# A change to a kernel

A Trainium2 kernel in raw Bass. Each change is traced through the code before it is run; then its result is given, and at the end why.

## The inputs

The reference program's inputs, by name, type and shape:

~~~text
x: float32 [6250, 512]
src: int32 [100000]
dst: int32 [100000]
L0_gnn_W_self1: float32 [512, 512]
L0_gnn_W_neigh1: float32 [512, 512]
L0_gnn_b1: float32 [512]
L0_gnn_W_self2: float32 [512, 512]
L0_gnn_W_neigh2: float32 [512, 512]
L0_gnn_b2: float32 [512]
L0_ffn_Wg: float32 [512, 8]
L0_ffn_W1: float32 [8, 512, 512]
L0_ffn_b1: float32 [8, 512]
L0_ffn_W2: float32 [8, 512, 512]
L0_ffn_b2: float32 [8, 512]
L0_ffn_gamma: float32 [8, 512]
L0_ffn_beta: float32 [8, 512]
~~~

## The kernel

This version passes the check below. Parts that the changes do not touch are left out, as marked.

~~~python
from contextlib import ExitStack
import numpy as np
import concourse.bass as bass
from concourse import mybir
F32 = mybir.dt.float32
F32R = mybir.dt.float32r
F16 = mybir.dt.float16
BF16 = mybir.dt.bfloat16
I32 = mybir.dt.int32
U32 = mybir.dt.uint32
ALU = mybir.AluOpType
ACT = mybir.ActivationFunctionType
AX = mybir.AxisListType
P = 128
N, D, E = 6250, 512, 100000
NE = 8
KC = D // P
NT = -(-N // P)
# ... lines 19 to 52 left out
LEAST = 2
YT = 2 * NT + LEAST * NE + 1
TQ = YT + 1
LQ = AHEAD + YT + TE
NB = NE * KC
NCH = NB // 2
SCAN0 = 4
SPLIT0 = SCAN0 + NCH + 4
assert SPLIT0 + NCH <= NT - 3
def start_of(g):
    return min(g * P, LAST)
def build(nc, x, src, dst, w_self1, w_neigh1, b1, w_self2, w_neigh2, b2, Wg, W1, eb1, W2, eb2, gamma, beta, out):
    xn_d = nc.dram_tensor("xn_scratch", (N, 2 * D), F16, kind="Internal").ap()
    h1_d = nc.dram_tensor("h1_scratch", (N, 2 * D), F16, kind="Internal").ap()
    xn2_d = nc.dram_tensor("xn2_scratch", (N, D), F32, kind="Internal").ap()
    gate_d = nc.dram_tensor("gate_scratch", (N, NE), F32, kind="Internal").ap()
    wsplit_d = nc.dram_tensor("expert_weights_scratch", (NCH, P, 2, 2, 2 * D), F16, kind="Internal").ap()
    wmax_d = nc.dram_tensor("weight_bounds_scratch", (P, 3), F32, kind="Internal").ap()
    with ExitStack() as ctx:
        def sem(name):
            return ctx.enter_context(nc.semaphore(name))
        def sbc(c, name, shape, dt=F32):
            return c.enter_context(nc.sbuf_tensor(name, shape, dt))
        def sb(name, shape, dt=F32):
            return sbc(ctx, name, shape, dt)
# ... lines 78 to 83 left out
        srcT = sb("srcT", [P, ETP], I32)
# ... lines 85 to 91 left out
        up_col = sb("up_col", [P, 2], F16)
# ... lines 93 to 96 left out
        bound_e = sb("bound_e", [P, 1], I32)
        inv2 = sb("inv2", [P, 1])
        sc2 = sb("sc2", [P, 1])
        sc2_e = sb("sc2_e", [P, 1], I32)
        re2 = sb("re2", [P, 1])
        rsel = sb("rsel", [2, 2])
        rseli = sb("rseli", [2, 2], I32)
        tab_tile = sb("tab_tile", [1, NT], I32)
# ... lines 105 to 111 stand in the diff
        idcode = sb("idcode", [P, NT])
        id_two = sb("id_two", [P, 2, 2], F32R)
        nobody = sb("nobody", [P, NT])
        tri = sb("tri", [P, NE, NE])
        lstq = sb("lstq", [P, LQ], I32)
        validq = sb("validq", [P, LQ])
        b1T = sb("b1T", [P, NE, KC])
# ... lines 119 to 124 left out
        wts_all = sb("wts", [P, 4, 2, KC, D], F32R)
        wts = [wts_all[:, 2 * i:2 * i + 2] for i in range(2)]
        wts_e = wts_all[:, 0:2].rearrange("p r h k n -> p r (h k n)").bitcast(F16).rearrange(
            "p r (c h m b n) -> p r c h m b n", c=2, h=2, m=2, b=2)
        store_all = sb("store_all", [P, 32, D])
        rows, w_raw = store_all[:, 0:SLOTS].bitcast(F16), store_all[:, 24:32].rearrange("p (m k) n -> p m k n", m=2)
        bias_all = sb("bias", [2, 2, D], F32R)
        bias = [bias_all[:, i, :] for i in range(2)]
        wg_s = sb("wg_s", [P, KC, NE])
# ... lines 134 to 136 left out
        with ExitStack() as c1:
            ln_in = [store_all[:, i * LN_ROWS:(i + 1) * LN_ROWS] for i in range(LN_IN)]
            ln_out = [store_all[:, LN_IN * LN_ROWS:(LN_IN + 1) * LN_ROWS].bitcast(F16) if i < 1 else
                      sbc(c1, f"ln_out{i}", [P, LN_ROWS, 2 * D], F16)[:] for i in range(LN_BUF)]
# ... lines 141 to 145 left out
            ed_i = sbc(c1, "ed_i", [EP, 2, EB, P], I32)
# ... lines 147 to 149 left out
            tid_i = sbc(c1, "tid_i", [EP, EB], I32)
            tid = sbc(c1, "tid", [EP, EB])
            thr_i = sbc(c1, "thr_i", [P, NT], I32)
# ... lines 153 to 155 left out
            iota_i = sbc(c1, "iota_i", [P, P], I32)
# ... lines 157 to 183 left out
            col_i = sbc(c1, "col_i", [P, COLS], I32)
            part_i = sbc(c1, "part_i", [P, 1], I32)
            part = sbc(c1, "part", [P, 1])
            ecol_i = sbc(c1, "ecol_i", [P, NE, NE], I32)
            erow_i = sbc(c1, "erow_i", [P, NE, NE], I32)
            ecol = sbc(c1, "ecol", [P, NE, NE])
            erow = sbc(c1, "erow", [P, NE, NE])
        with ExitStack() as c2:
            of_experts = sbc(c2, "of_experts", [P, 6 * 1024])
            sel = sbc(c2, "sel", [P, 2 * ST + 1, P], F16)
            sel_n = sbc(c2, "sel_n", [P, 2, P], F16)
            pair = of_experts[:, 0:D].bitcast(F16)
            agg_s = of_experts[:, 2 * D:3 * D]
            self_t = of_experts[:, D:2 * D].bitcast(F16)
            aT = sbc(c2, "aT", [P, 2, KC, P], F32R)
            sT = sbc(c2, "sT", [P, 2, KC, P], F32R)
# ... lines 200 to 203 left out
            w_halves = store_all[:, SLOTS:SLOTS + 4].rearrange("p a d -> p (a d)").bitcast(F16).rearrange(
# ... lines 205 to 207 left out
            scan_max = sbc(c2, "scan_max", [P, NCH, 2])
            scan_min = sbc(c2, "scan_min", [P, NCH, 2])
# ... lines 210 to 213 left out
            w_mask = sbc(c2, "w_mask", [P, 3], I32)
# ... lines 215 to 219 left out
            xT = w_raw[:, 1, 2].rearrange("p (k n) -> p k n", k=KC)
# ... lines 221 to 238 left out
            place_i = sbc(c2, "place_i", [P, 2], I32)
            row_i = sbc(c2, "row_i", [P, 2], I32)
            row_f = sbc(c2, "row_f", [P, 2])
            col_f = sbc(c2, "col_f", [P, 2])
            tq_i = sbc(c2, "tq_i", [1, TQ], I32)
            tq = sbc(c2, "tq", [1, TQ])
            ebase_i = sbc(c2, "ebase_i", [P, NE], I32)
            ebase = sbc(c2, "ebase", [P, NE])
        with ExitStack() as c3:
            m_x2, m_y2 = store_all[:, 13:15], store_all[:, 15:17]
            m_h, m_yb, m_n, m_ng = (store_all[:, i] for i in range(4))
# ... lines 250 to 256 stand in the diff
            m_r = sbc(c3, "m_r", [P, 1])
            m_rg = sbc(c3, "m_rg", [P, 1])
            m_b = sbc(c3, "m_b", [P, 1])
            m_g = sbc(c3, "m_g", [P, 2 * NE])
            m_gs = sbc(c3, "m_gs", [P, 1])
            idx_x = sbc(c3, "idx_x", [P, 2], I32)
            idx_g = sbc(c3, "idx_g", [P, 2], I32)
            idx_s = sbc(c3, "idx_s", [P, 2], I32)
            nrow = sbc(c3, "nrow", [P, NE])
            valid = sbc(c3, "valid", [P, NE, TE])
            ntile = sbc(c3, "ntile", [P, NE])
            t_tri = sbc(c3, "t_tri", [P, NE, NE])
            tcum = sbc(c3, "tcum", [P, NE])
            t_odd = sbc(c3, "t_odd", [1, 1], I32)
            t_cmp = sbc(c3, "t_cmp", [1, TQ, NE])
            t_e = sbc(c3, "t_e", [1, TQ])
            lst_d = sbc(c3, "lst_d", [P, NE, TE])
            lst_0 = sbc(c3, "lst_0", [P, NE])
            lall = sbc(c3, "lall", [P, NE, TE + 1])
            lst_v = sbc(c3, "lst_v", [P, NE, TE])
            lst = sbc(c3, "lst", [P, NE, TE], I32)
            gap, gexp, gsum, g0, g1 = (store_all[:, 18, i * NT:(i + 1) * NT] for i in range(5))
            gm, gm1 = (store_all[:, 19 + i, 0:NT * NE].rearrange("p (n e) -> p n e", e=NE) for i in range(2))
        ps = ctx.enter_context(nc.psum_tensor("ps", [P, 8, 512], F32))
# ... lines 281 to 289 left out
        mxT_p, mh_p, mhT_p, my_p = (ps[:, i, :] for i in range(4))
# ... lines 291 to 311 left out
        s_wraw = sem("s_wraw")
        s_wh = sem("s_wh")
        s_wl = sem("s_wl")
# ... lines 315 to 334 left out
        s_cnt = sem("s_cnt")
        M = {n: sem(f"m_{n}") for n in ("xT xHi xLo h hc hT hr hHi hLo y yb bst mv std r rg b norm gam out "
# ... lines 337 to 342 left out
        TAB_DONE = 36
        BOUNDED = 5
        SCALED = BOUNDED + 8
# ... lines 346 to 351 stand in the diff
        STORED = 16 * (NT + 1)
        CNT_DONE = 13
        ENDS = CNT_DONE - 3
        LISTED = 2 * NE + 2
        block = ctx.enter_context(nc.Block())
        def value(eng, cell, top):
            return eng.value_load(cell, min_val=0, max_val=top)
        def all_tiles(eng):
# ... lines 360 to 365 stand in the diff
                act.activation(wts[par][:, m, 0], w_raw[:, m], ACT.Copy).then_inc(s_whi, 1)
        def weights_lo(dve, n, par):
            for m in range(2):
                dve.wait_ge(s_whi, n * 2 + m + 1)
                dve.tensor_tensor(wts[par][:, m, 1], w_raw[:, m], wts[par][:, m, 0].bitcast(F32),
                                  ALU.subtract).then_inc(s_wlo, 1)
# ... lines 372 to 375 left out
        def all_xn(eng):
            for i in range(LN_BUF):
                eng.wait_ge(s_xn[i], 16 * (len(range(i, LN_CH, LN_BUF)) + (i == (LN_CH - 1) % LN_BUF)))
        def biases(dve):
# ... lines 380 to 386 left out
            dve.tensor_tensor(bias_all[:], bias_t[:], bias_raw[:], ALU.add).then_inc(s_bstep, 1)
# ... lines 388 to 391 left out
        def alone(eng, semaphore, v):
            eng.wait_ge(semaphore, v)
            eng.sem_inc(s_passed, 1)
        def within(v, top):
            return v if isinstance(v, int) else v.with_bounds(min_val=0, max_val=top)
        def layer(eng, l, hooks, step=None, ahead=0, opening=None, tail=None, loop_end=None, early=(), between={},
                  drain=None):
            head = HEAD[l]
            def cell(t, i):
                return t[0:1, i:i + 1] if isinstance(i, int) else t[0:1, bass.ds(i, 1)]
            def tiles_of(g):
                packed = value(eng, cell(tab_tile, g), ET * PACK + ET)
                return within(packed // PACK, ET), within(packed % PACK, ET)
            def tile(g, p, more={}, base=0):
                steps = step and not (isinstance(g, int) and g + ahead >= NT)
                if ahead:
                    e0, n = tiles_of(g)
                    with eng.If_lt(eng.to_reg(0), eng.to_reg(n)):
                        step(ST, g, p, value(eng, cell(tab_extra, g), NT * ET), within(e0 + ST, ETP - 1))
# ... lines 411 to 422 left out
                if ahead:
                    with eng.If_lt(eng.to_reg(0), eng.to_reg(n)):
                        x0 = value(eng, cell(tab_extra, g), NT * ET)
                        with eng.If_lt(eng.to_reg(1), eng.to_reg(n)):
                            with eng.Fori(1, n) as j:
                                step(ST, g, p, x0 + j, within(e0 + ST + j, ETP - 1))
                        loop_end(x0 + n)
                elif step:
                    with eng.If_lt(eng.to_reg(0), eng.to_reg(m)):
# ... lines 432 to 477 left out
        def _(sp):
# ... lines 479 to 561 left out
            sp.wait_ge(s_cnt, CNT_DONE)
# ... lines 563 to 573 left out
        def _(pool):
# ... lines 575 to 609 left out
            for l, rows_d in ((0, xn_d), (1, h1_d)):
# ... lines 611 to 615 left out
                for t in range(TT):
# ... lines 617 to 622 left out
                    pool.indirect_dma_start(
                        rows[:, t % SLOTS, :], None, rows_d,
                        bass.IndirectOffsetOnAxis(ap=srcT[:, t:t + 1], axis=0)).then_inc(s_rows[t % FLY], 16)
            def column(q):
                return lstq[:, q + AHEAD:q + AHEAD + 1] if isinstance(q, int) else lstq[:, bass.ds(q + AHEAD, 1)]
            def next_rows(q, half, landed):
                if landed is not None:
                    alone(pool, M["x"][half], landed)
                pool.tensor_copy(idx_x[:, half:half + 1], column(q)).then_inc(M["idx"], 1)
            def next_gates(q, half, landed):
                if landed is not None:
                    alone(pool, M["g"][half], landed)
                pool.tensor_copy(idx_g[:, half:half + 1], column(q)).then_inc(M["idxg"], 1)
            def next_places(q, half):
                pool.tensor_copy(idx_s[:, half:half + 1], column(q)).then_inc(M["idxs"], 1)
            def gather_x(q, half):
                if not (isinstance(q, int) and q < 2):
                    alone(pool, M["xT"], q - 1)
                alone(pool, M["idx"], q + 1)
                pool.indirect_dma_start(m_x2[:, half], None, xn2_d,
                                        bass.IndirectOffsetOnAxis(ap=idx_x[:, half:half + 1], axis=0)) \
                    .then_inc(M["x"][half], 16)
            def gather_gates(q, half):
                if not (isinstance(q, int) and q < 2):
                    alone(pool, M["gs"], q - 1)
                alone(pool, M["idxg"], q + 1)
                pool.indirect_dma_start(m_g[:, half * NE:(half + 1) * NE], None, gate_d,
                                        bass.IndirectOffsetOnAxis(ap=idx_g[:, half:half + 1], axis=0)) \
                    .then_inc(M["g"][half], 16)
            def scatter(q, half):
                if not (isinstance(q, int) and q == 0):
                    alone(pool, M["scat"], 16 * q)
                alone(pool, M["idxs"], q + 1)
                alone(pool, M["out"], q + 2)
                pool.indirect_dma_start(out, bass.IndirectOffsetOnAxis(ap=idx_s[:, half:half + 1], axis=0), m_y2[:, half], None,
# ... lines 658 to 670 stand in the diff
            next_rows(0, 0, None)
            gather_x(0, 0)
            next_rows(1, 1, None)
            gather_x(1, 1)
            pool.wait_ge(s_cnt, ENDS)
            places_of = [value(pool, tab_tiles[0:1, e:e + 1], YT - 1) + AHEAD for e in range(1, NE)]
            pool.wait_ge(s_lst, 3)
            for e, c in zip(range(1, NE), places_of):
                pool.wait_ge(s_lst, 2 * e + 1)
                pool.tensor_copy(lstq[:, bass.ds(c, TE)], lst[:, e, :]).then_inc(s_lst, 1)
                pool.wait_ge(s_lst, 2 * e + 2)
                pool.tensor_copy(validq[:, bass.ds(c, TE)], valid[:, e, :]).then_inc(s_lst, 1)
            own = pool.value_load(tab_end[0:1, 1:2], min_val=2 * NT, max_val=YT - 3)
            pool.wait_ge(s_lst, LISTED - 1)
            pool.tensor_copy(lstq[:, bass.ds(own + AHEAD, 1)], lstq[:, bass.ds(own + (AHEAD - 1), 1)]).then_inc(s_lst, 1)
            pool.wait_ge(s_lst, LISTED)
            next_rows(2, 0, 16)
            next_gates(0, 0, None)
            gather_x(2, 0)
            next_rows(3, 1, 16)
            pool.wait_ge(s_cnt, CNT_DONE)
            qT = all_tiles(pool)
            pool.wait_ge(s_gate_st, 48)
            for q in range(4):
                tile_m(q, q % 2, q // 2)
            with pool.Fori(2, within(qT // 2, YT // 2)) as q2:
# ... lines 697 to 702 stand in the diff
            alone(pool, M["scat"], 16 * (qe + 2))
            for half in range(2):
                alone(pool, M["x"][half], (qe + 6 - 2 * half) // 2 * 16)
        @block.scalar
        def _(act):
# ... lines 708 to 710 left out
            for j, lst in enumerate((src, dst)):
# ... lines 712 to 724 left out
            def ln_norm(c):
# ... lines 726 to 728 left out
                pn = slice(0, P if c < LN_CH - 1 else LN_LEFT)
# ... lines 730 to 744 left out
            for l in range(2):
                S = L[l]
                all_xn(act)
# ... lines 748 to 753 stand in the diff
                own, res_d, res = ((xn_d, h1_d, pair), (h1_d, out, x2_t))[l]
                act.dma_start(self_t[:], rows_at(own, 0)).then_inc(S["self"], 16)
                if l == 0:
# ... lines 757 to 760 left out
                def load_self(n, p):
                    if isinstance(n, int) and n >= NT:
                        return
                    alone(act, S["selfT"], n)
                    alone(act, S["self"], n * 16)
                    act.dma_start(self_t[:], rows_at(own, n)).then_inc(S["self"], 16)
                def load_x(n, p):
                    if not (isinstance(n, int) and n == 0):
                        alone(act, S["res"], n)
                        alone(act, S["xt"], n * 16)
                    act.dma_start(x_t, rows_at(x, n)).then_inc(S["xt"], 16)
                def store_res(n, p):
                    alone(act, S["res"], n + 1)
                    if not (isinstance(n, int) and n == 0):
                        alone(act, S["store"], n * 16)
                    for r in own_rows(n):
                        act.dma_start(rows_at(res_d, n)[r], res[r]).then_inc(S["store"], 16)
                def store_norm(n, p):
                    alone(act, S["xn2"], n + 1)
                    if not (isinstance(n, int) and n == 0):
                        alone(act, S["xst"], n * 16)
                    for r in own_rows(n):
                        act.dma_start(rows_at(xn2_d, n)[r], xn2_t[r]).then_inc(S["xst"], 16)
# ... lines 784 to 798 stand in the diff
                def load_bounds(c, p):
                    act.wait_ge(s_wmove, 16)
                    act.dma_start(of_experts[:, 3 * D:3 * D + 3 * P],
                                  wmax_d.rearrange("(a p) c -> a (p c)", a=1).to_broadcast([P, P * 3])).then_inc(s_wmove, 16)
                def store_split(c, p):
                    alone(act, s_wl, c + 3)
                    for h in range(2):
                        act.dma_start(wsplit_d[bass.ds(c, 1), :, h].rearrange("a p m n -> (a p) m n"),
                                      w_halves[:, h]).then_inc(s_wst, 16)
                def evac(g, p):
# ... lines 809 to 815 left out
                    act.activation(agg_s[:], agg_p[p], ACT.Identity,
                                   scale=by[:, g:g + 1] if isinstance(g, int) else
                                   by[:, bass.ds(g, 1)]).then_inc(S["evac"], 1)
# ... lines 819 to 826 left out
                def relu(n, p):
                    act.wait_ge(S["dense"], n + 1)
                    act.wait_ge(S["store"], n * 16)
                    act.activation(pair[:, 0:D], dense_p[l][p], ACT.Relu, scale=sc2[:, 0:1])
                    act.activation(h_t[:], dense_p[l][p], ACT.Relu, scale=sc2[:, 0:1]).then_inc(S["relu"], 1)
                def expert_hi(c, p):
                    alone(act, s_wraw, c * 32 + (NCH + 1) * 32)
# ... lines 834 to 869 left out
                if l == 0:
                    hooks[17] = [(relu, 1)]
                else:
# ... lines 873 to 880 stand in the diff
                act.wait_ge(M["h"], q)
                act.activation(m_xT[:, 0].rearrange("p k n -> p (k n)"), mxT_p, ACT.Identity, scale=UP).then_inc(M["xHi"], 1)
            def h_copy(q):
# ... lines 884 to 886 left out
            def h_relu(q, e):
                act.wait_ge(M["hT"], q + 1)
                act.wait_ge(M["hLo"], q)
                for k in range(KC):
                    bias = b1T[:, e, k:k + 1] if isinstance(e, int) else \
# ... lines 892 to 901 stand in the diff
                act.activation(m_std[:], m_mv[:, 1:2], ACT.Sqrt, bias=eps_col[:, 0:1],
                               scale=1.0).then_inc(M["std"], 1)
            def m_norm(q):
                act.wait_ge(M["b"], q + 1)
                act.wait_ge(M["gam"], q)
                act.activation(m_n, m_yb, ACT.Identity, bias=m_b[:, 0:1],
                               scale=m_rg[:, 0:1]).then_inc(M["norm"], 1)
            def expert_of_last(q):
                cell = tab_use[0:1, q:q + 1] if isinstance(q, int) else tab_use[0:1, bass.ds(q, 1)]
                return within(value(act, cell, (PACK + 1) * NE) % PACK, NE - 1)
            act.wait_ge(s_gate, 1)
# ... lines 913 to 940 stand in the diff
            def didv(ins, wait=False):
                kv[0] += 1
                ins.then_inc(s_constv, 1)
# ... lines 944 to 950 left out
            didv(dve.tensor_scalar(rsel[:, 1:2], rseli[:, 1:2], -2.0, 3.0, ALU.mult, ALU.add))
# ... lines 952 to 954 left out
            didv(dve.tensor_scalar(thr_hi[:], thr_lo[:], float(P), None, ALU.add))
# ... lines 956 to 966 left out
            didv(dve.tensor_scalar(idcode[:], thr[:], part[:, 0:1], -float(MID), ALU.add, ALU.add), wait=True)
# ... lines 968 to 980 left out
            def ln_stats(c):
                dve.wait_ge(s_ln_in[c % LN_IN], 16 * (c // LN_IN + 1 + (c == LN_CH - 1)))
                pn = slice(0, P if c < LN_CH - 1 else LN_LEFT)
# ... lines 984 to 1001 left out
            def ln_low(c):
                dve.wait_ge(s_ln_n, c + 1)
                pn = slice(0, P if c < LN_CH - 1 else LN_LEFT)
# ... lines 1005 to 1056 left out
            def tables2():
# ... lines 1058 to 1073 left out
                t(dve.scalar_tensor_tensor(out=tab_tile[:], in0=f_row[:], scalar=float(PACK), in1=n_row[:, 0:NT],
                                           op0=ALU.mult, op1=ALU.add), wait=False)
# ... lines 1076 to 1078 left out
                t(dve.tensor_tensor(ahead[:], tiles, over_b(b_first), ALU.subtract), wait=False)
                t(dve.scalar_tensor_tensor(out=base[:], in0=iota[0:EP, 0:NT], scalar=float(ST * PACK), in1=b_extra,
                                           op0=ALU.mult, op1=ALU.add))
                t(dve.tensor_scalar(in_win[:], ahead[:], 1.0, float(ST), ALU.add, ALU.min), wait=False)
                t(dve.tensor_scalar(in_more[:], ahead[:], float(1 - ST), 0.0, ALU.add, ALU.max))
                t(dve.tensor_tensor(in_more[:], in_more[:], over_b(b_more), ALU.min))
                t(dve.scalar_tensor_tensor(out=in_win[:], in0=in_win[:], scalar=float(PACK), in1=in_more[:],
                                           op0=ALU.mult, op1=ALU.add))
                t(dve.tensor_tensor(in_win[:], in_win[:], over_b(base[:]), ALU.add))
# ... lines 1088 to 1122 left out
            dve.sem_inc(s_wl, 2)
            dve.sem_inc(s_scan, 2)
            for l in range(2):
                S = L[l]
                all_xn(dve)
# ... lines 1128 to 1133 stand in the diff
                    dve.wait_ge(s_constv, CONSTV + 1)
                    dve.wait_ge(L[0]["rdeg"], NT)
                    dve.tensor_scalar(rdeg2[:], rdeg[:], re2[:, 0:1], None, ALU.mult).then_inc(s_rdeg2, 1)
                    dve.tensor_copy(run[:], ebase[:]).then_inc(s_constv, 1)
                    dve.wait_ge(s_constv, CONSTV + 3)
                def tile_iota(g, p):
                    dve.tensor_scalar(nodes_p[l][:, p, :], iota[:], start_col[:, g:g + 1] if isinstance(g, int) else
                                      start_col[:, bass.ds(g, 1)], None, ALU.add).then_inc(S["iota"], 1)
# ... lines 1142 to 1144 left out
                def selections(k, g, p, x, t):
# ... lines 1146 to 1155 left out
                    dve.tensor_tensor(
                        sel[:, s:s + w, :], nodes_p[l][:, p, :].unsqueeze(1).to_broadcast([P, w, P]),
                        dstT[:, bass.ds(t, w)].unsqueeze(2).to_broadcast([P, w, P]), ALU.is_equal) \
                        .then_inc(S["sel"] if k < ST else S["selx"], 1)
                def loop_end(x1):
                    alone(dve, S["selx"], x1)
# ... lines 1162 to 1168 left out
                def count(g, p):
# ... lines 1170 to 1172 left out
                    with nc.allow_low_precision(reason="whole numbers from 0 to ST are exact in float16"):
                        dve.tensor_reduce(out=sel_n[:, p, :], in_=sel[:, p * ST:(p + 1) * ST, :].rearrange("p k n -> p n k"),
                                          axis=AX.X, op=ALU.add).then_inc(S["seln"], 1)
                def over_degree(g, p):
                    dve.wait_ge(S["rdeg0"], g + 1)
                    dve.reciprocal(rdeg[:, g:g + 1] if isinstance(g, int) else rdeg[:, bass.ds(g, 1)],
                                   deg_m[:]).then_inc(S["rdeg"], 1)
                def low_half(n, p):
                    dve.wait_ge(S["relu"], n + 1)
                    dve.tensor_tensor(pair[:, D:2 * D], h_t[:], pair[:, 0:D], ALU.subtract).then_inc(S["res"], 1)
                def self_lo(n, p):
                    dve.wait_ge(S["selfHi"], n + 1)
                    dve.tensor_tensor(sT[:, 1].rearrange("p k n -> p (k n)"), sT_p,
                                      sT[:, 0].rearrange("p k n -> p (k n)").bitcast(F32),
                                      ALU.subtract).then_inc(S["selfLo"], 1)
                def agg_lo(n, p):
                    dve.wait_ge(S["aggHi"], n + 1)
                    dve.tensor_tensor(aT[:, 1].rearrange("p k n -> p (k n)"), aT_p,
                                      aT[:, 0].rearrange("p k n -> p (k n)").bitcast(F32),
                                      ALU.subtract).then_inc(S["aggLo"], 1)
                def scan(c, p):
                    alone(dve, s_wraw, c * 32 + 32)
                    for t, op in ((scan_max, ALU.max), (scan_min, ALU.min)):
                        i = dve.tensor_reduce(out=t[:, bass.ds(c, 1), :].rearrange("p a m -> p (a m)"), in_=raw_chunk[p],
                                              axis=AX.X, op=op)
                    i.then_inc(s_scan, 1)
                def own_bounds(c, p):
                    dve.wait_ge(s_scan, NCH + 2)
# ... lines 1201 to 1231 left out
                def expert_lo(c, p):
# ... lines 1233 to 1236 left out
                    i.then_inc(s_wl, 1)
                def residual(n, p):
# ... lines 1239 to 1242 left out
                    dve.scalar_tensor_tensor(out=x2_t[:], in0=dense_p[l][p], scalar=0.0, in1=x_t, op0=ALU.max,
                                             op1=ALU.add).then_inc(S["res"], 1)
# ... lines 1245 to 1270 left out
                def numbers(n, p):
# ... lines 1272 to 1274 left out
                    dve.tensor_scalar(of_node(n), ix8[:, 0:2], col_of(nobody, n), None, ALU.add).then_inc(S["e01"], 1)
# ... lines 1276 to 1281 left out
                def places(n, p):
# ... lines 1283 to 1288 left out
                    if isinstance(n, int) and n < 2:
                        dve.tensor_scalar(out_v[:], other_p, -1.0, float(P), ALU.mult, ALU.add).then_inc(s_pick, 1)
                def others(n, p):
                    dve.wait_ge(S["mask"], n + 1)
                    dve.tensor_tensor(out_s[:], mask[:, 0, :], mask[:, 1, :], ALU.add).then_inc(S["both"], 1)
                    if isinstance(n, int) and n < 2:
                        dve.sem_inc(s_pick, 1)
                        dve.wait_ge(S["both"], n + 1)
                        dve.tensor_scalar(out_m[:, n, :], out_s[:].bitcast(F32), -1.0, 1.0, ALU.mult, ALU.add).then_inc(s_pick, 1)
                def spares(n, p):
                    if isinstance(n, int) and n < 2:
# ... lines 1300 to 1302 left out
                        dve.tensor_scalar(out_r[:], out_w[:], -1.0, None, ALU.add).then_inc(s_pick, 1)
# ... lines 1304 to 1308 left out
                def positions(n, p):
                    dve.wait_ge(S["prod"], n + 1)
                    dve.tensor_reduce(out=place[:], in_=prod[:].rearrange("p j a e -> p j (a e)"), axis=AX.X, op=ALU.add).then_inc(S["place"], 1)
                    dve.tensor_tensor(run[:], run[:], pre_p[:, NE:2 * NE], ALU.add).then_inc(S["run"], 1)
# ... lines 1313 to 1321 left out
                def column(n, p):
                    dve.wait_ge(S["place"], n * PLACE + 4)
                    dve.tensor_tensor(col_f[:], place[:], row_f[:], ALU.subtract).then_inc(S["place"], 1)
# ... lines 1325 to 1337 left out
                def gate_gap():
                    dve.wait_ge(S["e01"], NT)
                    dve.tensor_tensor(gap, top2[:, 1, :], top2[:, 0, :], ALU.subtract).then_inc(s_gate, 1)
# ... lines 1341 to 1392 left out
                layer(dve, l, hooks, selections, ahead=1, loop_end=loop_end,
                      early=() if l else ((SCAN0, NCH, {14: [scan]}), (SPLIT0, NCH, {12: [expert_lo]})),
                      between={} if l else {0: {13: [other_weights]}, SCAN0 + NCH: {9: [own_bounds]}, SCAN0 + NCH + 2: {9: [weight_scales]}},
                      drain=drain if l else None)
            kc = [0]
            def cstep(ins):
                kc[0] += 1
                ins.then_inc(s_cnt, 1)
                dve.wait_ge(s_cnt, kc[0])
            def x_lo(q):
                dve.wait_ge(M["xHi"], q + 1)
                dve.scalar_tensor_tensor(out=m_xT[:, 1].rearrange("p k n -> p (k n)"), in0=mxT_p, scalar=UP,
                                         in1=m_xT[:, 0].rearrange("p k n -> p (k n)"), op0=ALU.mult,
                                         op1=ALU.subtract).then_inc(M["xLo"], 1)
# ... lines 1407 to 1410 left out
            cstep(dve.tensor_tensor(nrow[:], run[:], ebase[:], ALU.subtract))
# ... lines 1412 to 1415 left out
            pstep(dve.tensor_tensor(lst_0[:], lall[:, :, 1], lall[:, :, 0], ALU.subtract))
            pstep(dve.tensor_tensor(lst_0[:], lst_0[:], valid[:, :, 0], ALU.mult))
            pstep(dve.tensor_tensor(lall[:, :, 1], lst_0[:], lall[:, :, 0], ALU.add))
            def lists(es, out):
                pstep(dve.tensor_tensor(lst_d[:, es], lall[:, es, 1:TE + 1], lall[:, es, 0:TE], ALU.subtract))
                pstep(dve.tensor_tensor(lst_v[:, es], lst_d[:, es], valid[:, es], ALU.mult))
                return dve.scalar_tensor_tensor(out=out, in0=lst_v[:, es], scalar=float(MID), in1=lall[:, es, 0:TE],
                                                op0=ALU.add, op1=ALU.add)
            lists(0, lstq[:, AHEAD:AHEAD + TE]).then_inc(s_lst, 1)
            dve.tensor_copy(validq[:, AHEAD:AHEAD + TE], valid[:, 0, :]).then_inc(s_lst, 1)
            cstep(dve.tensor_reduce(out=ntile[:], in_=valid[0:P], axis=AX.X, op=ALU.add))
            cstep(dve.tensor_scalar(ntile[:], ntile[:], float(LEAST), None, ALU.max))
            cstep(dve.tensor_tensor(t_tri[:], tri[:], over_e(ntile[:]), ALU.mult))
            cstep(dve.tensor_reduce(out=tcum[:], in_=t_tri[:], axis=AX.X, op=ALU.add))
            dve.tensor_copy(tab_end[:, 1:2], tcum[0:1, NE - 1:NE])
            cstep(dve.tensor_copy(t_odd[:], tcum[0:1, NE - 1:NE]))
            cstep(dve.tensor_scalar(t_odd[:], t_odd[:], 1, None, ALU.bitwise_and))
# ... lines 1433 to 1438 stand in the diff
            gates()
            x_lo(0)
            cstep(dve.tensor_tensor(t_cmp[:], tq[:].unsqueeze(2).to_broadcast([1, TQ, NE]), over_q(tcum[0:1, :]),
                                    ALU.is_ge))
            cstep(dve.tensor_reduce(out=t_e[:], in_=t_cmp[:], axis=AX.X, op=ALU.add))
            dve.tensor_scalar(tab_use[:, 0:1], t_e[:, 0:1], float(PACK), None, ALU.mult)
            cstep(dve.scalar_tensor_tensor(out=tab_use[:, 1:TQ], in0=t_e[:, 1:TQ], scalar=float(PACK),
                                           in1=t_e[:, 0:TQ - 1], op0=ALU.mult, op1=ALU.add))
# ... lines 1447 to 1456 stand in the diff
                dve.scalar_tensor_tensor(out=m_yb, in0=my_p, scalar=y_sc[:, 0:1], in1=of_expert(0, e),
                                         op0=ALU.mult, op1=ALU.add).then_inc(M["yb"], 1)
            def m_stats(q):
                alone(dve, M["yb"], q + 1)
                dve.bn_stats(m_bst[:], m_yb).then_inc(M["bst"], 1)
            def m_moments(q):
                alone(dve, M["bst"], q + 1)
                dve.bn_aggr(m_mv[:], m_bst[:]).then_inc(M["mv"], 1)
            def m_gate(q, e, half, landed):
                alone(dve, M["g"][half], landed)
                dve.tensor_tensor(m_gs[:], m_g[:, bass.ds(half * NE + e, 1)],
                                  validq[:, q + AHEAD:q + AHEAD + 1] if isinstance(q, int) else
                                  validq[:, bass.ds(q + AHEAD, 1)], ALU.mult).then_inc(M["gs"], 1)
            def m_scales(q):
                dve.wait_ge(M["std"], q + 1)
                dve.reciprocal(m_r[:], m_std[:]).then_inc(M["r"], 1)
                dve.wait_ge(M["r"], q + 1)
                dve.wait_ge(M["gs"], q + 1)
                dve.tensor_tensor(m_rg[:], m_r[:], m_gs[:], ALU.mult).then_inc(M["rg"], 1)
                dve.wait_ge(M["rg"], q + 1)
                dve.scalar_tensor_tensor(out=m_b[:], in0=m_mv[:, 0:1], scalar=-1.0, in1=m_rg[:],
                                         op0=ALU.mult, op1=ALU.mult).then_inc(M["b"], 1)
            def times_gamma(q, e):
                dve.wait_ge(M["norm"], q + 1)
                dve.tensor_tensor(m_ng, m_n, of_expert(1, e), ALU.mult).then_inc(M["gam"], 1)
            def plus_beta(q, e, sent=None):
                alone(dve, M["gam"], q + 1)
                if not (isinstance(q, int) and q < 2):
                    dve.wait_ge(M["scat"], (q - 1 if sent is None else sent) * 16)
                dve.scalar_tensor_tensor(out=of_half(m_y2, q), in0=of_expert(2, e), scalar=m_gs[:, 0:1], in1=m_ng,
                                         op0=ALU.mult, op1=ALU.add).then_inc(M["out"], 1)
            def expert_before(q):
                cell = tab_use[0:1, q:q + 1] if isinstance(q, int) else tab_use[0:1, bass.ds(q, 1)]
                return within(value(dve, cell, (PACK + 1) * NE) % PACK, NE - 1)
# ... lines 1491 to 1530 stand in the diff
            pe.wait_ge(s_tab, 11)
            pe.transpose(ps[0:NT, 4, 0:EP], first_c[:], ident[0:EP, 0:EP])
            pe.transpose(ps[0:NT, 4, P:P + EP], end_c[:], ident[0:EP, 0:EP]).then_inc(s_tabT, 1)
# ... lines 1534 to 1564 left out
            for l in range(2):
# ... lines 1566 to 1571 left out
                def sums(k, g, p, x, t):
                    if k == ST:
                        pe.wait_ge(S["selx"], x + 1)
                        alone(pe, S["arr"], t + 1)
                    elif k % SELW == 0:
                        pe.wait_ge(S["sel"], g * NSEL + (k // SELW + 1))
                        alone(pe, S["arr"], t + min(SELW, ST - k))
# ... lines 1579 to 1675 left out
                hooks = {2 * k: [(dense(k), 1)] for k in range(2 * KC)}
# ... lines 1677 to 1683 left out
                def drain(z):
# ... lines 1685 to 1688 left out
                    for k in range(1, 2 * KC):
# ... lines 1690 to 1700 left out
            def x_t_m(q, half, landed):
                pe.wait_ge(M["x"][half], landed)
                pe.wait_ge(M["xLo"], q)
                for k in range(KC):
                    i = pe.transpose(mxT_p[:, k * P:(k + 1) * P], m_x2[:, half, k * P:(k + 1) * P], ident[:])
                i.then_inc(M["xT"], 1)
            def product_m(out_ap, w, lhs):
                for k in range(KC):
                    for a, b in ((0, 0), (1, 0), (0, 1)):
                        i = pe.matmul(out_ap, lhs[:, a, k, :], w(b, k), start=k == 0 and (a, b) == (0, 0),
                                      stop=k == KC - 1 and (a, b) == (0, 1))
                return i
            def mm1(q, w):
                pe.wait_ge(M["hc"], q)
                pe.wait_ge(M["xLo"], q + 1)
                product_m(mh_p, w(0), m_xT).then_inc(M["h"], 1)
            def h_t_m(q):
                pe.wait_ge(M["hc"], q + 1)
                pe.wait_ge(M["hr"], q)
# ... lines 1720 to 1729 stand in the diff
                return lambda m: lambda h, k: wts_e[:, bass.ds(e % 2, 1), k // 2, h, m, k % 2, :].rearrange("p r n -> p (r n)")
            def experts_of(q):
                cell = tab_use[0:1, q:q + 1] if isinstance(q, int) else tab_use[0:1, bass.ds(q, 1)]
                packed = value(pe, cell, (PACK + 1) * NE)
                return within(packed // PACK, NE), within(packed % PACK, NE - 1)
# ... lines 1735 to 1748 stand in the diff
            qT = all_tiles(pe)
            with pe.Fori(1, within(qT // 2, YT // 2)) as q2:
# ... lines 1751 to 1759 stand in the diff
    import concourse.bacc as bacc
    from concourse.bass_utils import run_bass_kernel_spmd
    nc = bacc.Bacc("TRN2", target_bir_lowering=False, num_devices=1)
# ... lines 1763 to 1771 left out
~~~

## The check

Each version is built for the chip and then run in the instruction-level simulator with its race detector on. The run must end, and the outputs must be finite and agree with the reference within bounds. A version can fail by a data race, a semaphore race, a deadlock, NaN or inf, wrong values, a read of memory that it has not written, or a refusal by the build. The simulator fills memory that was never written with NaN and refuses most reads of bytes that still belong to an earlier tile.

## Change 1, to the kernel above

~~~diff
--- before.py
+++ after.py
@@ -105,7 +105,7 @@
         tab_need = sb("tab_need", [1, ET // BATCH], I32)
         tab_extra = sb("tab_extra", [1, NT + 1], I32)
         tab_tiles = sb("tab_tiles", [1, NE + 1], I32)
-        tab_end = sb("tab_end", [1, 3], I32)
+        tab_end = sb("tab_end", [1, 4], I32)
         tab_use = sb("tab_use", [1, TQ], I32)
         rank0 = sb("rank0", [P, NE, TE])
         iota_c = sb("iota_c", [P, COLS])
@@ -250,7 +250,7 @@
             m_hr = store_all[:, 6].rearrange("p (k n) -> p k n", k=KC)
             gbb = store_all[:, 7:13].rearrange("p (r i) d -> p r i d", r=2)
             m_xT = sbc(c3, "m_xT", [P, 2, KC, P], F16)
-            m_hT = sbc(c3, "m_hT", [P, 2, KC, P], F16)
+            m_hT = sbc(c3, "m_hT", [P, 2, 2, KC, P], F16)
             m_bst = sbc(c3, "m_bst", [P, 6])
             m_mv = sbc(c3, "m_mv", [P, 2])
             m_std = sbc(c3, "m_std", [P, 1])
@@ -346,6 +346,7 @@
         NEED_DONE = 34
         EXPERT = 16 * (4 + 3)
         SPLIT_DONE = 32 * NCH + 1
+        RAW_DONE = 32 * (2 * NCH + 1)
         SCANNED = SCALED + 7
         SCALED_W = SCANNED + 12
         GATED = 8
@@ -360,6 +361,8 @@
             return eng.value_load(tab_tiles[0:1, NE:NE + 1], min_val=2 * NT, max_val=YT - 2)
         def last_but_one(eng):
             return eng.value_load(tab_end[0:1, 0:1], min_val=2 * NT - 2, max_val=YT - 4)
+        def third_last(eng):
+            return eng.value_load(tab_end[0:1, 2:3], min_val=2 * NT - 3, max_val=YT - 5)
         def weights_hi(act, n, par):
             act.wait_ge(s_raw, n * 32 + 32)
             for m in range(2):
@@ -658,13 +661,15 @@
                                         compute_op=ALU.add).then_inc(M["scat"], 16)
             def tile_m(q, half, pair):
                 gather_x(q + 3, 1 - half)
-                gather_gates(q, half)
+                if not isinstance(q, int) or q >= 1:
+                    gather_gates(q - 1, 1 - half)
                 next_rows(q + 4, half, pair * 16 + 32)
+                if not isinstance(q, int) or q >= 3:
+                    scatter(q - 3, 1 - half)
+                if not isinstance(q, int) or q >= 1:
+                    next_gates(q, half, None if isinstance(q, int) and q < 2 else pair * 16)
                 if not isinstance(q, int) or q >= 2:
-                    scatter(q - 2, half)
-                next_gates(q + 1, 1 - half, None if isinstance(q, int) and q == 0 else pair * 16 + half * 16)
-                if not isinstance(q, int) or q >= 1:
-                    next_places(q - 1, 1 - half)
+                    next_places(q - 2, half)
             pool.wait_ge(L[1]["store"], STORED)
             pool.wait_ge(L[1]["xst"], STORED)
             pool.wait_ge(s_lst, 2)
@@ -697,6 +702,9 @@
                 for half in range(2):
                     tile_m(q2 * 2 + half, half, q2)
             qe = last_but_one(pool)
+            gather_gates(qe + 1, 1)
+            scatter(third_last(pool), 1)
+            next_places(qe, 0)
             scatter(qe, 0)
             next_places(qe + 1, 1)
             scatter(qe + 1, 1)
@@ -748,6 +756,7 @@
                 if l == 1:
                     act.wait_ge(L[0]["store"], STORED)
                     act.wait_ge(L[0]["selfT"], NT)
+                    act.wait_ge(s_wraw, RAW_DONE)
                 else:
                     act.wait_ge(s_wset, 1)
                     act.wait_ge(s_boundP, 1)
@@ -784,15 +793,17 @@
                 def load_raw(c, p):
                     for m, w in enumerate((W1, W2)):
                         act.dma_start(raw_chunk[p][:, m].rearrange("p (b n) -> p b n", b=2),
-                                      w.rearrange("e (c b p) n -> (e c) p b n", b=2, p=P)[bass.ds(c, 1)]
+                                      w.rearrange("e (c b p) n -> (e c) p b n", b=2, p=P)[slice(c, c + 1) if isinstance(c, int) else bass.ds(within(c, NCH - 1), 1)]
                                       .rearrange("a p b n -> (a p) b n")).then_inc(s_wraw, 16)
                 def load_scan(c, p):
                     alone(act, s_scan, c + 1)
                     load_raw(c, p)
-                def load_split(c, p):
+                def load_first(c, p):
                     act.wait_ge(s_bound, SCANNED + 1)
-                    alone(act, s_wl, c + 1)
-                    load_raw(c, p)
+                    load_raw(0, 1 - p)
+                def load_next(c, p):
+                    alone(act, s_wl, c + 2)
+                    load_raw((c + 1) % NCH, 1 - p)
                 def store_bounds(c, p):
                     act.wait_ge(s_bound, SCANNED)
                     act.dma_start(wmax_d[:, :], w_abs3[:]).then_inc(s_wmove, 16)
@@ -873,8 +884,8 @@
                     hooks.update({4: [(sqrt2, 2)], 6: [(norm2, 2)], 8: [(store_norm, 2)], 10: [(xT_copy, 2)], 3: [(load_x, 1)]})
                 layer(act, l, hooks, early=() if l else
                       ((SCAN0, NCH, {4: [load_scan]}),
-                       (SPLIT0, NCH, {4: [load_split], 11: [expert_hi], 14: [store_split]})),
-                      between={SCAN0 + NCH: {12: [store_bounds]}, SCAN0 + NCH + 1: {12: [load_bounds]}},
+                       (SPLIT0, NCH, {2: [load_next], 11: [expert_hi], 14: [store_split]})),
+                      between={SCAN0 + NCH: {12: [store_bounds]}, SCAN0 + NCH + 1: {12: [load_bounds]}, SPLIT0 - 1: {4: [load_first]}},
                       drain=drain if l else None)
             def x_hi(q):
                 act.wait_ge(M["xT"], q + 1)
@@ -892,10 +903,11 @@
                         b1T[:, bass.ds(e, 1), k:k + 1].rearrange("p a k -> p (a k)")
                     i = act.activation(m_hr[:, k, :], mhT_p[:, k * P:(k + 1) * P], ACT.Relu, bias=bias)
                 i.then_inc(M["hr"], 1)
-            def h_hi(q):
+            def h_hi(q, half):
                 act.wait_ge(M["hr"], q + 1)
-                act.wait_ge(M["y"], q + 1)
-                act.activation(m_hT[:, 0].rearrange("p k n -> p (k n)"), m_hr[:].rearrange("p k n -> p (k n)"),
+                if not isinstance(q, int) or q >= 1:
+                    act.wait_ge(M["y"], q)
+                act.activation(m_hT[:, half, 0].rearrange("p k n -> p (k n)"), m_hr[:].rearrange("p k n -> p (k n)"),
                                ACT.Copy).then_inc(M["hHi"], 1)
             def m_sqrt(q):
                 act.wait_ge(M["mv"], q + 1)
@@ -913,28 +925,30 @@
             act.activation(gexp, gap, ACT.Exp).then_inc(s_gate, 1)
             act.wait_ge(s_b1P, 2)
             x_hi(0)
-            def tile_m(q):
+            def tile_m(q, half):
                 if not isinstance(q, int) or q >= 1:
                     h_relu(q - 1, 0 if isinstance(q, int) and q <= LEAST else expert_of_last(q))
-                    h_hi(q - 1)
-                if not isinstance(q, int) or q >= 2:
-                    m_sqrt(q - 2)
+                    h_hi(q - 1, 1 - half)
+                if not isinstance(q, int) or q >= 3:
+                    m_sqrt(q - 3)
                 h_copy(q)
-                if not isinstance(q, int) or q >= 2:
-                    m_norm(q - 2)
                 x_hi(q + 1)
-            for q in range(3):
-                tile_m(q)
-            act.wait_ge(s_cnt, CNT_DONE)
+                if not isinstance(q, int) or q >= 3:
+                    m_norm(q - 3)
+            for q in range(4):
+                if q == 3:
+                    act.wait_ge(s_cnt, CNT_DONE)
+                tile_m(q, q % 2)
             qT = all_tiles(act)
-            with act.Fori(3, qT) as q:
-                tile_m(q)
+            with act.Fori(2, within(qT // 2, YT // 2)) as q2:
+                for half in range(2):
+                    tile_m(q2 * 2 + half, half)
             qe = last_but_one(act)
             h_relu(qe + 1, expert_of_last(qe + 2))
-            h_hi(qe + 1)
-            for i in range(2):
-                m_sqrt(qe + i)
-                m_norm(qe + i)
+            h_hi(qe + 1, 1)
+            for q in (third_last(act), qe, qe + 1):
+                m_sqrt(q)
+                m_norm(q)
         @block.vector
         def _(dve):
             kv = [0]
@@ -1128,6 +1142,7 @@
                 if l == 1:
                     dve.wait_ge(L[0]["store"], STORED)
                     dve.wait_ge(s_wst, SPLIT_DONE)
+                    dve.wait_ge(s_wraw, RAW_DONE)
                     dve.wait_ge(s_const, CONST + 2)
                     dve.tensor_copy(ebase[:], ebase_i[:]).then_inc(s_constv, 1)
                     dve.tensor_copy(tq[:], tq_i[:]).then_inc(s_constv, 1)
@@ -1433,6 +1448,7 @@
             cstep(dve.tensor_scalar(tcum[0:1, NE - 1:NE], t_odd[:], tcum[0:1, NE - 1:NE], None, ALU.add))
             dve.tensor_copy(tab_tiles[:, 1:NE + 1], tcum[0:1, :])
             dve.tensor_scalar(tab_end[:, 2:3], tcum[0:1, NE - 1:NE], -3.0, None, ALU.add)
+            dve.tensor_scalar(tab_end[:, 3:4], tcum[0:1, NE - 1:NE], -4.0, None, ALU.add)
             cstep(dve.tensor_scalar(tab_end[:, 0:1], tcum[0:1, NE - 1:NE], -2.0, None, ALU.add))
             pstep(lists(slice(1, NE), lst[:, 1:NE, :]))
             dve.sem_inc(s_lst, 1)
@@ -1447,10 +1463,10 @@
             assert kc[0] == CNT_DONE
             def of_expert(i, e):
                 return gbb[:, bass.ds(e % 2, 1), i, :].rearrange("p a d -> p (a d)")
-            def h_lo(q):
+            def h_lo(q, half):
                 dve.wait_ge(M["hHi"], q + 1)
-                dve.tensor_tensor(m_hT[:, 1].rearrange("p k n -> p (k n)"), m_hr[:].rearrange("p k n -> p (k n)"),
-                                  m_hT[:, 0].rearrange("p k n -> p (k n)"), ALU.subtract).then_inc(M["hLo"], 1)
+                dve.tensor_tensor(m_hT[:, half, 1].rearrange("p k n -> p (k n)"), m_hr[:].rearrange("p k n -> p (k n)"),
+                                  m_hT[:, half, 0].rearrange("p k n -> p (k n)"), ALU.subtract).then_inc(M["hLo"], 1)
             def add_b2(q, e):
                 dve.wait_ge(M["y"], q + 2)
                 dve.wait_ge(M["norm"], q)
@@ -1491,40 +1507,40 @@
             dve.sem_inc(M["out"], 1)
             qT = all_tiles(dve)
             def tile_m(q, half, pair):
-                two = not isinstance(q, int) or q >= 2
-                if two:
-                    e = expert_before(q - 1)
-                    add_b2(q - 2, e)
-                    m_stats(q - 2)
-                    m_gate(q - 2, e, half, pair * 16)
-                    m_moments(q - 2)
+                three = not isinstance(q, int) or q >= 3
+                if three:
+                    e = expert_before(q - 2)
+                    add_b2(q - 3, e)
+                    m_stats(q - 3)
+                    m_gate(q - 3, e, 1 - half, pair * 16 if half else within((pair - 1) * 16, 16 * YT))
+                    m_moments(q - 3)
                 if not isinstance(q, int) or q >= 1:
-                    h_lo(q - 1)
-                if two:
-                    m_scales(q - 2)
-                    times_gamma(q - 2, e)
+                    h_lo(q - 1, 1 - half)
+                if three:
+                    m_scales(q - 3)
                 x_lo(q + 1)
-                if two:
-                    plus_beta(q - 2, e)
+                if three:
+                    times_gamma(q - 3, e)
+                    plus_beta(q - 3, e)
             for q in range(4):
                 tile_m(q, q % 2, q // 2)
             with dve.Fori(2, within(qT // 2, YT // 2)) as q2:
                 for half in range(2):
                     tile_m(q2 * 2 + half, half, q2)
             qe = last_but_one(dve)
-            sent = dve.value_load(tab_end[0:1, 2:3], min_val=2 * NT - 3, max_val=YT - 5)
-            for i in range(2):
-                q = qe + i
+            third = third_last(dve)
+            sent = dve.value_load(tab_end[0:1, 3:4], min_val=2 * NT - 4, max_val=YT - 6)
+            for i, q in enumerate((third, qe, qe + 1)):
                 e = expert_before(q + 1)
                 add_b2(q, e)
                 m_stats(q)
-                m_gate(q, e, i, qe // 2 * 16 + 16)
+                m_gate(q, e, (i + 1) % 2, qe // 2 * 16 + (16 if i else 0))
                 m_moments(q)
                 if i == 0:
-                    h_lo(qe + 1)
+                    h_lo(qe + 1, 1)
                 m_scales(q)
                 times_gamma(q, e)
-                plus_beta(q, e, sent + i)
+                plus_beta(q, e, sent + i if i else sent)
         @block.tensor
         def _(pe):
             pe.wait_ge(s_const, CONST)
@@ -1720,10 +1736,10 @@
                 for k in range(KC):
                     i = pe.transpose(mhT_p[:, k * P:(k + 1) * P], m_h[:, k * P:(k + 1) * P], ident[:])
                 i.then_inc(M["hT"], 1)
-            def mm2(q, w):
+            def mm2(q, w, half):
                 pe.wait_ge(M["yb"], q)
                 pe.wait_ge(M["hLo"], q + 1)
-                product_m(my_p, w(1), m_hT).then_inc(M["y"], 1)
+                product_m(my_p, w(1), m_hT[:, half]).then_inc(M["y"], 1)
             def weights_of(e):
                 if isinstance(e, int):
                     return lambda m: lambda h, k: wts_e[:, e % 2, k // 2, h, m, k % 2, :]
@@ -1735,14 +1751,14 @@
             pe.sem_inc(M["y"], 1)
             x_t_m(0, 0, 16)
             def tile_m(q, half, pair):
-                e, e_before = (0, 0) if isinstance(q, int) and q < LEAST else experts_of(q)
+                e = 0 if isinstance(q, int) and q < LEAST else experts_of(q)[0]
                 if not isinstance(q, int) or q >= 1:
                     h_t_m(q - 1)
                 pe.wait_ge(s_wset, e + 3)
                 mm1(q, weights_of(e))
                 x_t_m(q + 1, 1 - half, pair * 16 + (16 + half * 16))
-                if not isinstance(q, int) or q >= 1:
-                    mm2(q - 1, weights_of(e_before))
+                if not isinstance(q, int) or q >= 2:
+                    mm2(q - 2, weights_of(experts_of(q - 1)[1]), half)
             for q in range(2):
                 tile_m(q, q, 0)
             pe.wait_ge(s_cnt, CNT_DONE)
@@ -1751,9 +1767,10 @@
                 for half in range(2):
                     tile_m(q2 * 2 + half, half, q2)
             ql = last_but_one(pe) + 1
-            w = weights_of(experts_of(ql)[0])
+            e, e_before = experts_of(ql)
             h_t_m(ql)
-            mm2(ql, w)
+            mm2(ql - 1, weights_of(e_before), 0)
+            mm2(ql, weights_of(e), 1)
 _INS = ['x', 'src', 'dst', 'L0_gnn_W_self1', 'L0_gnn_W_neigh1', 'L0_gnn_b1', 'L0_gnn_W_self2', 'L0_gnn_W_neigh2',
         'L0_gnn_b2', 'L0_ffn_Wg', 'L0_ffn_W1', 'L0_ffn_b1', 'L0_ffn_W2', 'L0_ffn_b2', 'L0_ffn_gamma', 'L0_ffn_beta']
 def kernel(**inputs):
~~~

### Trace

1. The diff in order.
 - `tab_end` goes to 4 cells, and `m_hT` gains a leading half axis (2048 to 4096 bytes per partition).
 - `RAW_DONE = 32*(2*NCH+1)` is new. `third_last` reads `tab_end[2]`.
 - Pool `tile_m`: gates for q-1, scatter q-3, `next_gates(q)`, places q-2, and a longer tail.
 - ACT and DVE wait for `RAW_DONE` before layer 1.
 - ACT: `load_split` becomes `load_first` and `load_next`, touching `raw_chunk`, `s_wraw` and `s_wl`.
 - ACT: `h_hi` takes a half and a looser `M["y"]` wait; `m_sqrt` and `m_norm` lag 3; the loop is paired.
 - DVE: `tab_end[3]` is written, `h_lo` takes a half, `add_b2` to `plus_beta` lag 3, and the tail has three tiles.
 - PE: `mm2` lags 2 and takes a half.

2. `m_hT` reuse. PE pre-increments `M["y"]` by 1, so `mm2(q)` brings it to q+2. `h_hi(q)` waits for y>=q, which is `mm2(q-2)`, the last reader of that half. For q=1 it waits for 1, the initial value, on an unused half. `h_lo(q)` waits for hHi q+1, so it inherits that order. `m_hr` is protected by `act.wait_ge(M["hLo"], q)` in `h_relu`. Halves: PE tile q uses `half` for q-2, and ACT and DVE use `1 - half` for q-1. They agree.

3. Experts. `tab_use[q]` packs expert(q)*PACK + expert(q-1). PE uses `experts_of(q - 1)[1]` = expert(q-2). DVE `expert_before(q-2)` gives expert(q-3). ACT at q=3 reads `expert_of_last(3)`, now behind `act.wait_ge(s_cnt, CNT_DONE)`. PE's first register tile is q=2, after its own s_cnt wait. All match.

4. Pool. Tile 1 issues gates 0 (idxg>=1), then `next_gates(1,1,None)` makes idxg 2. Tile 2 issues gates 1 and rewrites `idx_g[0]` after g[0]>=16. Tile 3 scatters 0 with idxs>=1 and out>=2. For a middle q, gates q-1 need gs>=q-2, from `m_gate(q-3)` in DVE tile q, which needs gates q-3 from Pool tile q-2. No cycle. `next_places(q-2)` rewrites the slot of scatter q-4, and `scatter(q-3)` has just waited for scat>=16(q-3).

5. DVE gate counts. At q=3, half=1, pair=1: tile 0 needs g[0]>=16, and pair*16=16. At q=4, pair=2: tile 1 needs g[1]>=16, and (2-1)*16=16. Tail: tile qT-3 waits for (qT-2)/2*16 on half 1; tiles qT-2 and qT-1 wait for qT/2*16 on halves 0 and 1. These are exact.

6. Tail. With qT=100: Pool issues gates 99 (gs>=98, which is `m_gate(97)`), scatter 97, places 98, scatter 98, places 99, scatter 99. `sent`=96, and `plus_beta(97)` needs scat>=96*16. The next two need 97*16 and 98*16. PE runs `mm2(98)` on half 0 and `mm2(99)` on half 1, with yb>=98 from `add_b2(97)`. ACT's y>=99 for `h_hi(99)` is met by `mm2(97)`. The chain ends.

7. Could the steady loop deadlock? DVE tile q needs y>=q-1 (PE tile q-1), hHi(q-1) and std(q-3), both before ACT's `h_copy(q)`. Then `x_lo(q+1)` needs xHi, issued before `m_norm(q-3)`. Next `times_gamma` waits for the norm. This order is consistent. If expert loads into `gbb` gate `s_wset`, an expert with exactly two tiles would hold PE before `x_t_m(q+1)` while `plus_beta(q-3)` sits after `x_lo(q+1)`. The SP lines are left out. On average 12500/8 rows give about 13 tiles per expert, so the case is unlikely here.

8. Small buffers. `add_b2(q)` waits for norm>=q, protecting `m_yb`, `m_b` and `m_rg`; `m_norm` waits for gam>=q, protecting `m_n`. `tab_end[2]` and `[3]` are written before the later cstep on DVE that Pool and ACT reach through CNT_DONE. The c3 total cannot be formed; growth is 2 KiB.

9. Raw weight buffers. NE=8 and KC=4 give NCH=16 and SPLIT0=24. Scan issues 16 loads, so `s_wraw`=512. `load_first` at tile 23, p=1, fills `raw_chunk[0]`; `load_next(0)` at tile 24 fills `raw_chunk[1]`. `load_next(c)` overwrites chunk c-1 after s_wl>=c+2. As `dve.sem_inc(s_wl, 2)` seeds it, that is `expert_lo(c-1)` done. Total loads are 16+1+16=33, so `RAW_DONE`=1056 fits, including the wrapped reload of chunk 0. Data reuse is ordered.

10. Can the counts on `s_wraw` identify a load? `expert_hi(c)` has `alone(act, s_wraw, c * 32 + (NCH + 1) * 32)`: 544 for c=0. Before it, ACT issues chunk 0 (512 to 544) at tile 23 and chunk 1 (544 to 576) at slot 2 of tile 24, while `expert_hi` stands at slot 11. `load_next(0)` waits only for s_wl>=2, true from the start. So 64 increments may be pending when 544 is awaited, and chunk 1's can supply part of them.

11. Does another wait prove chunk c landed before load c+1 is issued? At c=5, chunk 5 is issued in `load_next(4)`. ACT then waits in `expert_hi(4)` for 672, chunk 4's count, and `load_next(5)` waits for s_wl>=7, which is `expert_lo(4)`. Neither speaks of chunk 5, whose count 704 is first awaited by `expert_hi(5)`, after chunk 6 is issued. The old order issued `load_split(c+1)` after `expert_hi(c)` had waited for c, so only one load was pending.

12. Could the common ACT queue save it? The Trainium skill's DMA page says completion is not FIFO per issuing engine, and that two in-flight DMAs on one semaphore can let a wait pass before the earlier has landed. It asks for one semaphore per in-flight slot. The surrounding code follows that: `load_self` first waits for `S["self"]` n*16, `load_x` for `S["xt"]`, and gathers use `M["x"][half]`. `load_scan` also prefetches: load c needs only scan(c-2), and its remaining order would run through left-out hooks, so it settles nothing. For `load_next` the wait on chunk c's landing is on ACT itself and later than the next issue.

13. Weighing. The lagged expert pipeline balances in counts, halves and experts. The early raw load leaves the wait at 544, and each later one, satisfiable by increments of two chunks' DMAs. It stands in layer 0, before the expert pipeline, and exists on every trip. A semaphore race is forecast; the remaining doubt is how the detector treats DMAs of one queue.

Verdict before the run: it fails with a semaphore race (chance of passing: 21 in 100).

### Result

The version failed with a semaphore race.

~~~text
SemaphoreRace: Activation (I-17203) waits for semaphore $128 s_wraw >= 544, which can be met by Activation (I-17132) (incremented it to 528), Activation (I-17133) (incremented it to 544) and also by Activation (I-17193) (incremented it to 560), Activation (I-17194) (incremented it to 576): on hardware the wait may pass after either.
~~~

## Trying a fix

Steps 10 and 11 found it: the `s_wraw` >= 544 wait is `expert_hi(0)`; 528 and 544 are chunk 0's two DMAs, 560 and 576 those of `load_next(0)`. The repair makes `load_next` await chunk c before issuing its successor, keeping the early load.

~~~diff
--- before.py
+++ after.py
@@ -803,4 +803,5 @@
                     load_raw(0, 1 - p)
                 def load_next(c, p):
+                    alone(act, s_wraw, c * 32 + (NCH + 1) * 32)
                     alone(act, s_wl, c + 2)
                     load_raw((c + 1) % NCH, 1 - p)
~~~

Each later pair of increments now follows the 32 that `expert_hi` counts: 544 before chunk 1, up to 1024 before the wrapped reload that ends at 1056. The awaited chunk was issued one tile earlier by ACT itself, so no cycle arises, and no buffer grows. The remaining risk is a fault hidden later, likely in the left-out SP weight loads against the lagged `mm2` and `plus_beta`. Chance of passing: 74 in 100.

The patched version passed the check.

The pass confirms the missing wait: chunk c's full count now precedes the issue of chunk c+1, so the patch cures the race; it was not run on a chip. The lagged pipeline and the load at slot 2 stay. What goes is the overlap of two pending chunks on `s_wraw`, and the later wait in `expert_hi` repeats one already passed. The forecast's risk in the SP loads guessed at left-out lines; no fault showed there.

## Why change 1 failed

The rule comes from the Trainium skill's DMA page: DMAs in flight on one semaphore can fill an earlier one's count. Where a wait counts a DMA's increments, an uncounted increment is safe only when ordered after the wait or after the counted increments. The old `load_split` came one tile later, behind the previous `expert_hi`; the `s_wl` guard protects buffer reuse alone. On a chip `expert_hi`, whose body is left out, could then take stale weights from `raw_chunk` (not run).

The trace in hindsight. The forecast of a semaphore race was right, and steps 10 and 11 decided it; their counts hold. Step 7 on `s_wset` and step 12 on `load_scan` rest on left-out lines. The patched version keeps the whole lagged expert pipeline, and its pass supports steps 2 to 6 under this check and shows that step 7's possible deadlock does not occur with these inputs. The doubt in step 13 is settled: being issued on one queue did not order these DMAs for the checker.

To carry over. When a change issues a DMA earlier for prefetch, list every DMA pending on that semaphore at each wait. The load for chunk c+1 must be ordered after the wait for chunk c or after chunk c's increments, or be counted by that wait, or use another semaphore. A guard on buffer reuse need not give this: with two buffers it speaks only of chunk c-1.
